# A change to a kernel

A Trainium2 kernel in Tile for eight cores. Each change is traced through the code before it is run; then its result is given, and at the end why.

## The reference

~~~python
import numpy as np
import jax
import jax.numpy as jnp
def _softmax(x, axis=-1):
    return jax.nn.softmax(x, axis=axis)
def _gelu(x):
    return jax.nn.gelu(x, approximate=True)
def _silu(x):
    return jax.nn.silu(x)
def _sigmoid(x):
    return jax.nn.sigmoid(x)
def _layernorm(x, axis=-1, eps=1e-05):
    m = jnp.mean(x, axis=axis, keepdims=True)
    v = jnp.var(x, axis=axis, keepdims=True)
    return (x - m) / jnp.sqrt(v + eps)
def _scatter_add(tgt, idx, src, axis=0):
    return tgt.at[idx].add(src)
def _segment_sum(src, seg, n):
    return jax.ops.segment_sum(src, seg, n)
kernel_name = 'mk_sandwich_d1_jaxref_r4_263028'
def setup_float32(seed: int=0):
    np.random.seed(seed)
    _w = jnp.asarray
    def _L0_attn_setup():
        import jax, jax.numpy as jnp
        import numpy as np
        B, S, DM = (2, 512, 512)
        H, KVH, HD = (16, 4, 128)
        REP = H // KVH
        ROPE_BASE = 10000.0
        EPS = 1e-06
        def _rope_tables(seq_len, dim):
            inv_freq = 1.0 / ROPE_BASE ** (jnp.arange(0, dim, 2, dtype=jnp.float32) / dim)
            t = jnp.arange(seq_len, dtype=jnp.float32)
            freqs = jnp.outer(t, inv_freq)
            emb = jnp.concatenate([freqs, freqs], -1)
            return (jnp.cos(emb), jnp.sin(emb))
        def _rotate_half(x):
            d = x.shape[-1] // 2
            return jnp.concatenate([-x[..., d:], x[..., :d]], axis=-1)
        key = jax.random.key(0)
        k0, k1, k2, k3, k4 = jax.random.split(key, 5)
        w = lambda k, o, i: jax.random.normal(k, (o, i), jnp.float32) * (1.0 / np.sqrt(i))
        return {'x': jax.random.normal(k0, (B, S, DM), jnp.float32), 'Wq': w(k1, H * HD, DM), 'Wk': w(k2, KVH * HD, DM), 'Wv': w(k3, KVH * HD, DM), 'Wo': w(k4, DM, H * HD)}
    _L0_attn_in = _L0_attn_setup()
    def _L0_ffn_setup():
        import jax, jax.numpy as jnp
        import numpy as np
        def _sparsify_2to4(h):
            B, S, I = h.shape
            g = h.reshape(B, S, I // 4, 4)
            a = jnp.abs(g)
            _, idx = jax.lax.top_k(a, 2)
            pos = jnp.arange(4)
            mask = (pos == idx[..., 0:1]) | (pos == idx[..., 1:2])
            return (g * mask.astype(g.dtype)).reshape(B, S, I)
        key = jax.random.key(0)
        k1, k2, k3, k4 = jax.random.split(key, 4)
        B, S, H, I = (4, 512, 512, 2048)
        x = jax.random.normal(k1, (B, S, H), dtype=jnp.float32)
        w_gate = jax.random.normal(k2, (H, I), dtype=jnp.float32) / np.sqrt(H)
        w_up = jax.random.normal(k3, (H, I), dtype=jnp.float32) / np.sqrt(H)
        w_down = jax.random.normal(k4, (I, H), dtype=jnp.float32) / np.sqrt(I)
        return {'x': x, 'w_gate': w_gate, 'w_up': w_up, 'w_down': w_down}
    _L0_ffn_in = _L0_ffn_setup()
    _d = {'L0_attn_x': _L0_attn_in['x'], 'L0_attn_Wq': _L0_attn_in['Wq'], 'L0_attn_Wk': _L0_attn_in['Wk'], 'L0_attn_Wv': _L0_attn_in['Wv'], 'L0_attn_Wo': _L0_attn_in['Wo'], 'L0_ffn_w_gate': _L0_ffn_in['w_gate'], 'L0_ffn_w_up': _L0_ffn_in['w_up'], 'L0_ffn_w_down': _L0_ffn_in['w_down']}
    _x0 = _d['L0_attn_x']
    _d['L0_attn_x'] = jax.random.normal(jax.random.fold_in(jax.random.key(0), 1), (2, 1024, 512), dtype=_x0.dtype)
    del _x0
    return _d
def reference_float32(L0_attn_x, L0_attn_Wq, L0_attn_Wk, L0_attn_Wv, L0_attn_Wo, L0_ffn_w_gate, L0_ffn_w_up, L0_ffn_w_down):
    def _L0_attn_ref(x, Wq, Wk, Wv, Wo):
        import jax, jax.numpy as jnp
        import numpy as np
        B, S, DM = (2, 512, 512)
        H, KVH, HD = (16, 4, 128)
        REP = H // KVH
        ROPE_BASE = 10000.0
        EPS = 1e-06
        def _rope_tables(seq_len, dim):
            inv_freq = 1.0 / ROPE_BASE ** (jnp.arange(0, dim, 2, dtype=jnp.float32) / dim)
            t = jnp.arange(seq_len, dtype=jnp.float32)
            freqs = jnp.outer(t, inv_freq)
            emb = jnp.concatenate([freqs, freqs], -1)
            return (jnp.cos(emb), jnp.sin(emb))
        def _rotate_half(x):
            d = x.shape[-1] // 2
            return jnp.concatenate([-x[..., d:], x[..., :d]], axis=-1)
        bsz, seq_len, _ = x.shape
        q = (x @ Wq.T).reshape(bsz, seq_len, H, HD).transpose(0, 2, 1, 3)
        k = (x @ Wk.T).reshape(bsz, seq_len, KVH, HD).transpose(0, 2, 1, 3)
        v = (x @ Wv.T).reshape(bsz, seq_len, KVH, HD).transpose(0, 2, 1, 3)
        cos, sin = _rope_tables(seq_len, HD)
        cos, sin = (cos[None, None], sin[None, None])
        q = q * cos + _rotate_half(q) * sin
        k = k * cos + _rotate_half(k) * sin
        k = jnp.repeat(k, REP, axis=1)
        v = jnp.repeat(v, REP, axis=1)
        qf = jax.nn.elu(q) + 1.0
        kf = jax.nn.elu(k) + 1.0
        qf_t = qf.transpose(2, 0, 1, 3)
        kf_t = kf.transpose(2, 0, 1, 3)
        v_t = v.transpose(2, 0, 1, 3)
        def step(carry, inp):
            state, z = carry
            q_s, k_s, v_s = inp
            state = state + k_s[..., :, None] * v_s[..., None, :]
            z = z + k_s
            num = jnp.einsum('bhe,bhed->bhd', q_s, state)
            den = jnp.einsum('bhe,bhe->bh', q_s, z)[..., None] + EPS
            return ((state, z), num / den)
        init = (jnp.zeros((bsz, H, HD, HD), x.dtype), jnp.zeros((bsz, H, HD), x.dtype))
        _, out = jax.lax.scan(step, init, (qf_t, kf_t, v_t))
        out = out.transpose(1, 0, 2, 3).reshape(bsz, seq_len, H * HD)
        return out @ Wo.T
    def _L0_ffn_ref(x, w_gate, w_up, w_down):
        import jax, jax.numpy as jnp
        import numpy as np
        def _sparsify_2to4(h):
            B, S, I = h.shape
            g = h.reshape(B, S, I // 4, 4)
            a = jnp.abs(g)
            _, idx = jax.lax.top_k(a, 2)
            pos = jnp.arange(4)
            mask = (pos == idx[..., 0:1]) | (pos == idx[..., 1:2])
            return (g * mask.astype(g.dtype)).reshape(B, S, I)
        h = jax.nn.silu(jnp.einsum('bsh,hi->bsi', x, w_gate)) * jnp.einsum('bsh,hi->bsi', x, w_up)
        h_sparse = _sparsify_2to4(h)
        return jnp.einsum('bsi,ih->bsh', h_sparse, w_down)
    x = L0_attn_x
    x = x + _layernorm(_L0_attn_ref(_layernorm(x, axis=-1), L0_attn_Wq, L0_attn_Wk, L0_attn_Wv, L0_attn_Wo), axis=-1)
    x = x + _layernorm(_L0_ffn_ref(_layernorm(x, axis=-1), L0_ffn_w_gate, L0_ffn_w_up, L0_ffn_w_down), axis=-1)
    return x
_drawn_inputs = setup_float32
def setup_float32(seed=0):
    import zlib
    import numpy as np
    out = dict(_drawn_inputs(seed))
    spreads = {}
    factors = {}
    for name, (base, spread) in spreads.items():
        noise = np.random.default_rng([zlib.crc32(name.encode()), seed]).standard_normal(out[name].shape)
        drawn = base * np.exp(spread * noise) if base else spread * noise
        out[name] = jnp.asarray(drawn.astype(out[name].dtype))
    for name, factor in factors.items():
        out[name] = (out[name] * factor).astype(out[name].dtype)
    return out
def setup_inputs():
    return {k: jnp.asarray(v).astype(jnp.bfloat16) for k, v in setup_float32(0).items()}
def reference(**inputs):
    out = reference_float32(**{k: v.astype(jnp.float32) for k, v in inputs.items()})
    return jax.tree.map(lambda v: v.astype(jnp.bfloat16), out)
~~~

## The kernel

This version passes the check below.

~~~python
import numpy as np
import ml_dtypes
import concourse.bass as bass
from concourse import mybir
from concourse.libnrt import (
    PhysicalAddress,
    get_dma_mask_from_physical,
    logical_to_physical_core_id,
)
BF = mybir.dt.bfloat16
F32 = mybir.dt.float32
U16 = mybir.dt.uint16
ALU = mybir.AluOpType
ACTF = mybir.ActivationFunctionType
POOL = mybir.EngineType.Pool
S = 1024
D = 512
NH = 4
HD = 128
NT = 4
HSCALE = 2.0**-40
def input_shard_spec():
    g = ("core_b", "hbm")
    return {
        "L0_attn_x": ("core_a", None, None),
        "L0_attn_Wq": (g, None),
        "L0_attn_Wk": (g, None),
        "L0_attn_Wv": (g, None),
        "L0_attn_Wo": (None, g),
    }
def _rope_tables():
    inv = 1.0 / 10000.0 ** (np.arange(0, HD, 2, dtype=np.float32) / HD)
    fr = np.outer(np.arange(S, dtype=np.float32), inv.astype(np.float32)).T
    cos, sin = np.cos(fr), np.sin(fr)
    c = np.concatenate([cos, cos], 0)
    s = np.concatenate([sin, -sin], 0)
    return c.astype(ml_dtypes.bfloat16), s.astype(ml_dtypes.bfloat16)
def _arm_rank(arm):
    return arm.logical % 8, arm.logical - arm.logical % 8
def _peer(arm, rank):
    _, base = _arm_rank(arm)
    phys = logical_to_physical_core_id(base + rank, arm.node_id_4, trn_type="TRN2")
    me = int(arm) % 128
    return PhysicalAddress.from_phys(phys, node_id=arm.node_id_4), get_dma_mask_from_physical(me, phys)
def kernel(tc, ins, outs):
    nc = tc.nc
    V, A, G, PE, SP = nc.vector, nc.scalar, nc.gpsimd, nc.tensor, nc.sync
    x, wq, wk, wv, wo = (ins["L0_attn_" + n] for n in ("x", "Wq", "Wk", "Wv", "Wo"))
    wg, wu, wd = (ins["L0_ffn_w_" + n] for n in ("gate", "up", "down"))
    out = outs[0]
    cos_np, sin_np = _rope_tables()
    cos_d = nc.inline_tensor(cos_np, name="rope_cos")
    sin_d = nc.inline_tensor(sin_np, name="rope_sin")
    idn_d = nc.inline_tensor(np.eye(128).astype(ml_dtypes.bfloat16), name="ident")
    pid = nc.sync.partition_id()
    j_own = pid % 4
    with (
        tc.tile_pool(name="const", bufs=1) as cp,
        tc.tile_pool(name="work", bufs=2) as wp,
        tc.tile_pool(name="work1", bufs=1) as w1,
        tc.tile_pool(name="small", bufs=4) as sp_,
        tc.tile_pool(name="psum", bufs=5, space=bass.MemoryType.PSUM) as pp,
        tc.tile_pool(name="psum_n", bufs=1, space=bass.MemoryType.PSUM) as ppn,
        tc.tile_pool(name="psum_s", bufs=1, space=bass.MemoryType.PSUM) as pps,
    ):
        def ps(shape, dt=F32):
            return pp.tile(shape, dt, name="ps", tag="ps")
        R = [cp.tile([128, 4, D], BF, name=f"recv{h}") for h in range(2)]
        O = [cp.tile([128, 8, D], BF, name=f"outall{h}") for h in range(2)]
        for h in range(2):
            G.memset(O[h][:], 0.0)
        xs = cp.tile([128, 8, D], BF, name="xs")
        xt = x[0, :, :].rearrange("(t p) d -> p t d", p=128)
        wk_sb = cp.tile([128, D], BF, name="wk_sb")
        wv_sb = cp.tile([128, D], BF, name="wv_sb")
        wq_sb = cp.tile([128, 4, D], BF, name="wq_sb")
        wo_sb = cp.tile([128, 4, 512], BF, name="wo_sb")
        idn = cp.tile([128, 128], BF, name="idn")
        cos = cp.tile([128, S], BF, name="cos")
        sin = cp.tile([128, S], BF, name="sin")
        SP.dma_start(out=xs[:, 0:2, :], in_=xt[:, 0:2, :])
        A.dma_start(out=idn[:], in_=idn_d[:, :])
        SP.dma_start(out=xs[:, 2:4, :], in_=xt[:, 2:4, :])
        A.dma_start(out=wk_sb[:], in_=wk[:, :])
        SP.dma_start(out=wq_sb[:], in_=wq[:, :].rearrange("(o p) d -> p o d", p=128))
        SP.dma_start(out=wv_sb[:], in_=wv[:, :])
        SP.dma_start(out=cos[:], in_=cos_d[:, :])
        SP.dma_start(out=sin[:], in_=sin_d[:, :])
        SP.dma_start(out=wo_sb[:], in_=wo[:, :].rearrange("(o p) d -> p o d", p=128))
        SP.dma_start(out=xs[:, 4:8, :], in_=xt[:, 4:8, :])
        xo = cp.tile([128, 2, D], BF, name="xo")
        for h in range(2):
            SP.dma_start(out=xo[:, h, :], in_=x[0, bass.ds(j_own * 128 + h * 512, 128), :])
        wg_sb = cp.tile([128, 4, 2048], BF, name="wg_sb")
        wu_sb = cp.tile([128, 4, 2048], BF, name="wu_sb")
        wd_sb = cp.tile([128, 4, 4, D], BF, name="wd_sb")
        SP.dma_start(out=wg_sb[:], in_=wg[:, :].rearrange("(k p) i -> p k i", p=128))
        SP.dma_start(out=wu_sb[:], in_=wu[:, :].rearrange("(k p) i -> p k i", p=128))
        SP.dma_start(out=wd_sb[:], in_=wd[:, :].rearrange("(b p j) d -> p b j d", p=128, j=4))
        mhalf = cp.tile([128, 1], F32, name="mhalf")
        V.memset(mhalf[:], -0.5)
        cc = tc.collective(
            replica_groups=[list(range(8))],
            shared_outs=[R[0][:], R[1][:], O[0][:], O[1][:]],
            sems=6,
        )
        with cc as cc:
            _body(tc, nc, locals(), ps, out)
def _body(tc, nc, L, ps, out):
    V, A, G, PE, SP = nc.vector, nc.scalar, nc.gpsimd, nc.tensor, nc.sync
    cp, wp, w1, sp_, pps, ppn, cc = L["cp"], L["wp"], L["w1"], L["sp_"], L["pps"], L["ppn"], L["cc"]
    xs, xo, R, O = L["xs"], L["xo"], L["R"], L["O"]
    idn, cos, sin = (L[n] for n in ("idn", "cos", "sin"))
    wg_sb, wu_sb, wd_sb = L["wg_sb"], L["wu_sb"], L["wd_sb"]
    def wtrans(name, blocks):
        n = len(blocks(0))
        dst = cp.tile([128, 4, n * 128], BF, name=name)
        if n == 1:
            p = ps([128, 4, 128], BF)
            for k in range(4):
                PE.transpose(p[:, k, :], blocks(k)[0], idn[:])
            A.copy(dst[:].rearrange("p k o -> p (k o)"), p[:].rearrange("p k o -> p (k o)"))
        else:
            for k in range(4):
                p = ps([128, n, 128], BF)
                for i, b in enumerate(blocks(k)):
                    PE.transpose(p[:, i, :], b, idn[:])
                A.copy(dst[:, k, :], p[:].rearrange("p k o -> p (k o)"))
        return dst
    xnT = [cp.tile([128, 4, 512], BF, name=f"xnT{h}") for h in range(2)]
    def stats(src):
        st = sp_.tile([128, 6], F32, name="st")
        V.bn_stats(st[:], src)
        mv = sp_.tile([128, 2], F32, name="mv")
        V.bn_aggr(mv[:], st[:])
        return mv
    def rstd(mv, eps=1e-5):
        r = sp_.tile([128, 1], F32, name="rstd")
        ve = sp_.tile([128, 1], F32, name="ve")
        V.tensor_scalar(ve[:], mv[:, 1:2], eps, None, op0=ALU.add)
        G.tensor_tensor(r[:], ve[:], L["mhalf"][:], op=ALU.pow)
        return r
    def norm_T(src, dst):
        mv = stats(src)
        r = rstd(mv)
        xn = wp.tile([128, D], BF, name="xn")
        V.tensor_scalar(xn[:], src, mv[:, 0:1], r[:], op0=ALU.subtract, op1=ALU.mult)
        p = ps([128, 4, 128], BF)
        for k in range(4):
            PE.transpose(p[:, k, :], xn[:, k * 128 : (k + 1) * 128], idn[:])
        A.copy(dst, p[:])
    def ln_half(h):
        for t in range(NT):
            norm_T(xs[:, h * NT + t, :], xnT[h][:, :, t * 128 : (t + 1) * 128])
    wkT = wtrans("wkT", lambda k: [L["wk_sb"][:, k * 128 : (k + 1) * 128]])
    ln_half(0)
    wqT = wtrans("wqT", lambda k: [L["wq_sb"][:, o, k * 128 : (k + 1) * 128] for o in range(4)])
    wvT = wtrans("wvT", lambda k: [L["wv_sb"][:, k * 128 : (k + 1) * 128]])
    woT = wtrans("woT", lambda k: [L["wo_sb"][:, o, k * 128 : (k + 1) * 128] for o in range(4)])
    S_ps = pps.tile([128, 129], F32, name="S_ps")
    S_sb = [cp.tile([128, 129], BF, name=f"S_sb{c}") for c in range(7)]
    def features(h, lhs, n, dst):
        q = wp.tile([128, n, 512], BF, name="q_raw", tag="q_raw")
        for i in range(n):
            p = ps([128, 512])
            for k in range(4):
                PE.matmul(p[:], lhsT=lhs(i, k), rhs=xnT[h][:, k, :], start=k == 0, stop=k == 3)
            A.copy(q[:, i, :], p[:])
        sl = slice(h * 512, (h + 1) * 512)
        bc = lambda t, lo, hi: t[lo:hi, sl].unsqueeze(1).to_broadcast([hi - lo, n, 512])
        a = wp.tile([128, n, 512], BF, name="ra", tag="ra")
        b = wp.tile([128, n, 512], BF, name="rb", tag="rb")
        V.tensor_tensor(a[:], q[:], bc(cos, 0, 128), op=ALU.mult)
        V.tensor_tensor(b[0:64], q[64:128], bc(sin, 64, 128), op=ALU.mult)
        V.tensor_tensor(b[64:128], q[0:64], bc(sin, 0, 64), op=ALU.mult)
        r = wp.tile([128, n, 512], BF, name="rr", tag="rr")
        V.tensor_tensor(r[:], a[:], b[:], op=ALU.add)
        e, rl = q, a
        A.activation(e[:], r[:], ACTF.Exp)
        A.activation(rl[:], r[:], ACTF.Relu)
        V.tensor_scalar(e[:], e[:], 1.0, None, op0=ALU.min)
        V.tensor_tensor(dst, e[:], rl[:], op=ALU.add)
    def attention_half(h):
        kT = cp.tile([128, 512], BF, name=f"kT{h}")
        features(h, lambda i, k: wkT[:, k, :], 1, kT[:].unsqueeze(1))
        p = ps([128, 4, 128])
        v = cp.tile([128, 4, 129], BF, name=f"v{h}")
        G.memset(v[:, :, 128:129], 1.0)
        for t in range(NT):
            for k in range(4):
                PE.matmul(p[:, t, :], lhsT=xnT[h][:, k, t * 128 : (t + 1) * 128], rhs=wvT[:, k, :], start=k == 0, stop=k == 3)
        A.copy(v[:, :, 0:128], p[:])
        kk = cp.tile([128, 4, 128], BF, name=f"kk{h}")
        p = ps([128, 4, 128], BF)
        for t in range(NT):
            PE.transpose(p[:, t, :], kT[:, t * 128 : (t + 1) * 128], idn[:])
        A.copy(kk[:], p[:])
        qf = cp.tile([128, NH, 512], BF, name=f"qf{h}")
        for hp in range(2):
            features(h, lambda i, k: wqT[:, k, (2 * hp + i) * 128 : (2 * hp + i + 1) * 128], 2, qf[:, 2 * hp : 2 * hp + 2, :])
        part = cp.tile([128, 4, D], BF, name=f"part{h}")
        for t in range(NT):
            c = h * NT + t
            ts_ = slice(t * 128, (t + 1) * 128)
            s_ps = ps([128, NH, 128])
            PE.matmul(s_ps[:], lhsT=kT[:, ts_], rhs=qf[:, :, ts_], start=True, stop=True)
            s_raw = wp.tile([128, NH, 128], BF, name="s_raw")
            A.copy(s_raw[:], s_ps[:])
            sc = wp.tile([128, NH, 128], BF, name="sc")
            G.affine_select(sc[:], s_raw[:], pattern=[[0, NH], [1, 128]], compare_op=ALU.is_ge, fill=0.0, base=0, channel_multiplier=-1)
            nd = ppn.tile([128, 2, 512], F32, name="nd")
            for i in range(NH):
                o = nd[:, i // 2, (i % 2) * 129 : (i % 2 + 1) * 129]
                if c > 0:
                    PE.matmul(o, lhsT=qf[:, i, ts_], rhs=S_sb[c - 1][:], start=True, stop=False)
                PE.matmul(o, lhsT=sc[:, i, :], rhs=v[:, t, :], start=c == 0, stop=True)
            nd4 = nd[:, :, 0:258].rearrange("p a (b e) -> p a b e", e=129)
            rd = sp_.tile([128, 2, 2, 1], F32, name="rd")
            V.tensor_scalar(rd[:], nd4[:, :, :, 128:129], 1e-6, None, op0=ALU.add)
            V.reciprocal(rd[:], rd[:])
            on = wp.tile([128, 2, 2, 128], BF, name="on")
            V.tensor_tensor(on[:], nd4[:, :, :, 0:128], rd[:].to_broadcast([128, 2, 2, 128]), op=ALU.mult)
            if c < 7:
                PE.matmul(S_ps[:], lhsT=kk[:, t, :], rhs=v[:, t, :], start=c == 0, stop=c == 6, skip_group_check=True)
                V.tensor_copy(S_sb[c][:], S_ps[:])
            o_ps = ps([128, NH, 128], BF)
            for i in range(NH):
                PE.transpose(o_ps[:, i, :], on[:, i // 2, i % 2, :], idn[:])
            oT = wp.tile([128, NH, 128], BF, name="oT")
            A.copy(oT[:], o_ps[:])
            y = ps([128, D])
            for hb in range(NH):
                PE.matmul(y[:], lhsT=oT[:, hb, :], rhs=woT[:, hb, :], start=hb == 0, stop=hb == NH - 1)
            A.copy(part[:, t, :], y[:])
        for arm in tc.SwitchCoreId([POOL], n=256):
            me, _ = _arm_rank(arm)
            tr = []
            for j in range(4):
                pa, mask = _peer(arm, me // 4 * 4 + j)
                assert mask >> (4 * j) & 0xF == 0xF
                tr.append(
                    bass.RemoteDMATransfer(
                        dma_engine_mask=0xF << (4 * j),
                        srcs=[part[:, j, :]],
                        dsts=[bass.Dst(R[h][:, me % 4, :], rid=pa.rid, pnc=pa.pnc, write_sem=cc.sems[h].sem)],
                        alu_op=bass.HOSTGEN_ALU_COPY,
                    )
                )
            cc.remote_dma_fused(tr)
        cc.wait_inc(cc.sems[h], 16, acquire=[R[h][:]])
    def ffn_unit(u):
        y01 = w1.tile([128, 2, D], F32, name="y01")
        V.tensor_tensor(y01[:], R[u][:, 0:2, :], R[u][:, 2:4, :], op=ALU.add)
        y = w1.tile([128, D], F32, name="ysum")
        V.tensor_tensor(y[:], y01[:, 0, :], y01[:, 1, :], op=ALU.add)
        mv = stats(y[:])
        r = rstd(mv)
        V.tensor_scalar(y[:], y[:], mv[:, 0:1], r[:], op0=ALU.subtract, op1=ALU.mult)
        x2 = cp.tile([128, D], F32, name=f"x2_{u}")
        V.tensor_tensor(x2[:], y[:], xo[:, u, :], op=ALU.add)
        x2T = cp.tile([128, 4, 128], BF, name=f"x2T{u}")
        norm_T(x2[:], x2T[:])
        d = ps([128, D])
        for b in range(4):
            gt, up = ps([128, 4, 128]), ps([128, 4, 128])
            for w, dst in ((wg_sb, gt), (wu_sb, up)):
                for j in range(4):
                    for k in range(4):
                        PE.matmul(dst[:, j, :], lhsT=w[:, k, bass.ds(b * 512 + j, 128, step=4)], rhs=x2T[:, k, :], start=k == 0, stop=k == 3)
            sg = wp.tile([128, 4, 128], BF, name="sg")
            A.activation(sg[:], gt[:], ACTF.Silu)
            hh = wp.tile([128, 4, 128], BF, name="hh")
            V.scalar_tensor_tensor(hh[:], up[:], HSCALE, sg[:], op0=ALU.mult, op1=ALU.mult)
            key = wp.tile([128, 4, 128], U16, name="key")
            hb = hh[:].bitcast(U16)
            for j in range(4):
                V.tensor_scalar(key[:, j, :], hb[:, j, :], 2, 3 - j, op0=ALU.logical_shift_left, op1=ALU.bitwise_or)
            k4 = key[:].rearrange("p (a b) t -> p a b t", b=2)
            hi = wp.tile([128, 2, 128], U16, name="hi")
            lo = wp.tile([128, 2, 128], U16, name="lo")
            V.tensor_tensor(hi[:], k4[:, :, 0, :], k4[:, :, 1, :], op=ALU.max)
            V.tensor_tensor(lo[:], k4[:, :, 0, :], k4[:, :, 1, :], op=ALU.min)
            t1 = wp.tile([128, 128], U16, name="t1")
            t2 = wp.tile([128, 128], U16, name="t2")
            V.tensor_tensor(t1[:], hi[:, 0, :], hi[:, 1, :], op=ALU.min)
            V.tensor_tensor(t2[:], lo[:, 0, :], lo[:, 1, :], op=ALU.max)
            V.tensor_tensor(t1[:], t1[:], t2[:], op=ALU.max)
            m = wp.tile([128, 4, 128], BF, name="mask")
            V.tensor_tensor(m[:], key[:], t1[:].unsqueeze(1).to_broadcast([128, 4, 128]), op=ALU.is_ge)
            hm = wp.tile([128, 4, 128], BF, name="hm")
            V.tensor_tensor(hm[:], hh[:], m[:], op=ALU.mult)
            for j in range(4):
                PE.matmul(d[:], lhsT=hm[:, j, :], rhs=wd_sb[:, b, j, :], start=b == 0 and j == 0, stop=b == 3 and j == 3)
        mv = stats(d[:])
        r = rstd(mv, 1e-5 * HSCALE**2)
        dn = w1.tile([128, D], F32, name="dn")
        V.tensor_scalar(dn[:], d[:], mv[:, 0:1], r[:], op0=ALU.subtract, op1=ALU.mult)
        o = cp.tile([128, D], BF, name=f"o{u}")
        V.tensor_tensor(o[:], dn[:], x2[:], op=ALU.add)
        sa, sb = cc.sems[2 + 2 * u], cc.sems[3 + 2 * u]
        for arm in tc.SwitchCoreId([POOL], n=256):
            me, _ = _arm_rank(arm)
            pa, mask = _peer(arm, 0)
            cc.remote_dma_fused(
                [
                    bass.RemoteDMATransfer(
                        dma_engine_mask=mask,
                        srcs=[o[:]],
                        dsts=[bass.Dst(O[u][:, me, :], rid=pa.rid, pnc=pa.pnc, write_sem=(sa if me < 4 else sb).sem)],
                        alu_op=bass.HOSTGEN_ALU_COPY,
                    )
                ]
            )
            if me == 0:
                cc.wait_inc(sa, 4 * 16, acquire=[O[u][:, 0:4, :]])
                cc.wait_inc(sb, 4 * 8, acquire=[O[u][:, 4:8, :]])
        for b in range(2):
            SP.dma_start(
                out=out[b, u * 512 : (u + 1) * 512, :].rearrange("(j p) d -> p j d", p=128),
                in_=O[u][:, 4 * b : 4 * b + 4, :],
            )
    attention_half(0)
    ln_half(1)
    attention_half(1)
    ffn_unit(0)
    ffn_unit(1)
~~~

## The check

Each version is built for the chip and then run in the instruction-level simulator with its race detector on. The run must end, and the outputs must be finite and agree with the reference within bounds. A version can fail by a data race, a semaphore race, a deadlock, NaN or inf, wrong values, a read of memory that it has not written, or a refusal by the build. The simulator fills memory that was never written with NaN and refuses most reads of bytes that still belong to an earlier tile. Tile gives a tile its slot at its first write; tiles of one tag take their slots in the order in which the code first writes them, while other ready work may be reordered; a deadlock over slots is found when the kernel is built.

## Change 1, to the kernel above

~~~diff
--- before.py
+++ after.py
@@ -17,7 +17,7 @@
 D = 512
 NH = 4
 HD = 128
-NT = 4
+NT = 8
 HSCALE = 2.0**-40
 def input_shard_spec():
     g = ("core_b", "hbm")
@@ -31,10 +31,9 @@
 def _rope_tables():
     inv = 1.0 / 10000.0 ** (np.arange(0, HD, 2, dtype=np.float32) / HD)
     fr = np.outer(np.arange(S, dtype=np.float32), inv.astype(np.float32)).T
-    cos, sin = np.cos(fr), np.sin(fr)
-    c = np.concatenate([cos, cos], 0)
-    s = np.concatenate([sin, -sin], 0)
-    return c.astype(ml_dtypes.bfloat16), s.astype(ml_dtypes.bfloat16)
+    c = np.concatenate([np.cos(fr)] * 2, 0).reshape(HD, 8, 1, 128)
+    s = np.concatenate([np.sin(fr), -np.sin(fr)], 0).reshape(HD, 8, 1, 128)
+    return np.concatenate([c, s], 2).astype(ml_dtypes.bfloat16)
 def _arm_rank(arm):
     return arm.logical % 8, arm.logical - arm.logical % 8
 def _peer(arm, rank):
@@ -44,90 +43,75 @@
     return PhysicalAddress.from_phys(phys, node_id=arm.node_id_4), get_dma_mask_from_physical(me, phys)
 def kernel(tc, ins, outs):
     nc = tc.nc
-    V, A, G, PE, SP = nc.vector, nc.scalar, nc.gpsimd, nc.tensor, nc.sync
+    V, A, G, SP = nc.vector, nc.scalar, nc.gpsimd, nc.sync
     x, wq, wk, wv, wo = (ins["L0_attn_" + n] for n in ("x", "Wq", "Wk", "Wv", "Wo"))
     wg, wu, wd = (ins["L0_ffn_w_" + n] for n in ("gate", "up", "down"))
-    out = outs[0]
-    cos_np, sin_np = _rope_tables()
-    cos_d = nc.inline_tensor(cos_np, name="rope_cos")
-    sin_d = nc.inline_tensor(sin_np, name="rope_sin")
+    rope_d = nc.inline_tensor(_rope_tables(), name="rope")
     idn_d = nc.inline_tensor(np.eye(128).astype(ml_dtypes.bfloat16), name="ident")
     pid = nc.sync.partition_id()
     j_own = pid % 4
     with (
         tc.tile_pool(name="const", bufs=1) as cp,
         tc.tile_pool(name="work", bufs=2) as wp,
-        tc.tile_pool(name="work1", bufs=1) as w1,
         tc.tile_pool(name="small", bufs=4) as sp_,
-        tc.tile_pool(name="psum", bufs=5, space=bass.MemoryType.PSUM) as pp,
-        tc.tile_pool(name="psum_n", bufs=1, space=bass.MemoryType.PSUM) as ppn,
-        tc.tile_pool(name="psum_s", bufs=1, space=bass.MemoryType.PSUM) as pps,
+        tc.tile_pool(name="psum", bufs=1, space=bass.MemoryType.PSUM) as pp,
+        tc.tile_pool(name="psum_m", bufs=3, space=bass.MemoryType.PSUM) as pm,
     ):
-        def ps(shape, dt=F32):
-            return pp.tile(shape, dt, name="ps", tag="ps")
         R = [cp.tile([128, 4, D], BF, name=f"recv{h}") for h in range(2)]
         O = [cp.tile([128, 8, D], BF, name=f"outall{h}") for h in range(2)]
+        mhalf = cp.tile([128, 1], F32, name="mhalf")
+        V.memset(mhalf[:], -0.5)
         for h in range(2):
-            G.memset(O[h][:], 0.0)
-        xs = cp.tile([128, 8, D], BF, name="xs")
+            V.memset(O[h][:], 0.0)
+        xs = cp.tile([128, NT, D], BF, name="xs")
         xt = x[0, :, :].rearrange("(t p) d -> p t d", p=128)
-        wk_sb = cp.tile([128, D], BF, name="wk_sb")
-        wv_sb = cp.tile([128, D], BF, name="wv_sb")
+        wkv_sb = cp.tile([128, 2, D], BF, name="wkv_sb")
         wq_sb = cp.tile([128, 4, D], BF, name="wq_sb")
-        wo_sb = cp.tile([128, 4, 512], BF, name="wo_sb")
+        wo_sb = cp.tile([128, 4, D], BF, name="wo_sb")
         idn = cp.tile([128, 128], BF, name="idn")
-        cos = cp.tile([128, S], BF, name="cos")
-        sin = cp.tile([128, S], BF, name="sin")
-        SP.dma_start(out=xs[:, 0:2, :], in_=xt[:, 0:2, :])
-        A.dma_start(out=idn[:], in_=idn_d[:, :])
-        SP.dma_start(out=xs[:, 2:4, :], in_=xt[:, 2:4, :])
-        A.dma_start(out=wk_sb[:], in_=wk[:, :])
-        SP.dma_start(out=wq_sb[:], in_=wq[:, :].rearrange("(o p) d -> p o d", p=128))
-        SP.dma_start(out=wv_sb[:], in_=wv[:, :])
-        SP.dma_start(out=cos[:], in_=cos_d[:, :])
-        SP.dma_start(out=sin[:], in_=sin_d[:, :])
-        SP.dma_start(out=wo_sb[:], in_=wo[:, :].rearrange("(o p) d -> p o d", p=128))
-        SP.dma_start(out=xs[:, 4:8, :], in_=xt[:, 4:8, :])
+        rope = cp.tile([128, NT, 2, 128], BF, name="rope_sb")
         xo = cp.tile([128, 2, D], BF, name="xo")
-        for h in range(2):
-            SP.dma_start(out=xo[:, h, :], in_=x[0, bass.ds(j_own * 128 + h * 512, 128), :])
         wg_sb = cp.tile([128, 4, 2048], BF, name="wg_sb")
         wu_sb = cp.tile([128, 4, 2048], BF, name="wu_sb")
         wd_sb = cp.tile([128, 4, 4, D], BF, name="wd_sb")
-        SP.dma_start(out=wg_sb[:], in_=wg[:, :].rearrange("(k p) i -> p k i", p=128))
-        SP.dma_start(out=wu_sb[:], in_=wu[:, :].rearrange("(k p) i -> p k i", p=128))
-        SP.dma_start(out=wd_sb[:], in_=wd[:, :].rearrange("(b p j) d -> p b j d", p=128, j=4))
-        mhalf = cp.tile([128, 1], F32, name="mhalf")
-        V.memset(mhalf[:], -0.5)
-        cc = tc.collective(
+        wqr = wq[:, :].rearrange("(o p) d -> p o d", p=128)
+        SP.dma_start(out=xs[:, 0, :], in_=xt[:, 0, :])
+        A.dma_start(out=idn[:], in_=idn_d[:, :])
+        SP.dma_start(out=wkv_sb[:, 0, :], in_=wk[:, :])
+        A.dma_start(out=wkv_sb[:, 1, :], in_=wv[:, :])
+        SP.dma_start(out=wq_sb[:], in_=wqr)
+        A.dma_start(out=xs[:, 1, :], in_=xt[:, 1, :])
+        SP.dma_start(out=rope[:, 0:2], in_=rope_d[:, 0:2])
+        SP.dma_start(out=xs[:, 2:4, :], in_=xt[:, 2:4, :])
+        SP.dma_start(out=wo_sb[:], in_=wo[:, :].rearrange("(o p) d -> p o d", p=128))
+        SP.dma_start(out=rope[:, 2:8], in_=rope_d[:, 2:8])
+        SP.dma_start(out=xs[:, 4:8, :], in_=xt[:, 4:8, :])
+        for h in range(2):
+            SP.dma_start(out=xo[:, h, :], in_=x[0, bass.ds(j_own * 128 + h * 512, 128), :])
+        for q in range(2):
+            hs = slice(q * 1024, (q + 1) * 1024)
+            SP.dma_start(out=wg_sb[:, :, hs], in_=wg[:, hs].rearrange("(k p) i -> p k i", p=128))
+            SP.dma_start(out=wu_sb[:, :, hs], in_=wu[:, hs].rearrange("(k p) i -> p k i", p=128))
+        wdr = wd[:, :].rearrange("(b p j) d -> p b j d", p=128, j=4)
+        for q in range(2):
+            SP.dma_start(out=wd_sb[:, 2 * q : 2 * q + 2], in_=wdr[:, 2 * q : 2 * q + 2])
+        with tc.collective(
             replica_groups=[list(range(8))],
             shared_outs=[R[0][:], R[1][:], O[0][:], O[1][:]],
             sems=6,
-        )
-        with cc as cc:
-            _body(tc, nc, locals(), ps, out)
-def _body(tc, nc, L, ps, out):
+        ) as cc:
+            ET = mybir.EngineType
+            with tc.manual_schedule(engines={ET.PE, ET.DVE, ET.Activation, ET.Pool}):
+                _body(tc, nc, locals(), outs[0])
+def _body(tc, nc, L, out):
     V, A, G, PE, SP = nc.vector, nc.scalar, nc.gpsimd, nc.tensor, nc.sync
-    cp, wp, w1, sp_, pps, ppn, cc = L["cp"], L["wp"], L["w1"], L["sp_"], L["pps"], L["ppn"], L["cc"]
-    xs, xo, R, O = L["xs"], L["xo"], L["R"], L["O"]
-    idn, cos, sin = (L[n] for n in ("idn", "cos", "sin"))
-    wg_sb, wu_sb, wd_sb = L["wg_sb"], L["wu_sb"], L["wd_sb"]
-    def wtrans(name, blocks):
-        n = len(blocks(0))
-        dst = cp.tile([128, 4, n * 128], BF, name=name)
-        if n == 1:
-            p = ps([128, 4, 128], BF)
-            for k in range(4):
-                PE.transpose(p[:, k, :], blocks(k)[0], idn[:])
-            A.copy(dst[:].rearrange("p k o -> p (k o)"), p[:].rearrange("p k o -> p (k o)"))
-        else:
-            for k in range(4):
-                p = ps([128, n, 128], BF)
-                for i, b in enumerate(blocks(k)):
-                    PE.transpose(p[:, i, :], b, idn[:])
-                A.copy(dst[:, k, :], p[:].rearrange("p k o -> p (k o)"))
-        return dst
-    xnT = [cp.tile([128, 4, 512], BF, name=f"xnT{h}") for h in range(2)]
+    cp, wp, sp_, pp, pm, cc = (L[n] for n in ("cp", "wp", "sp_", "pp", "pm", "cc"))
+    xs, xo, R, O, idn, rope = (L[n] for n in ("xs", "xo", "R", "O", "idn", "rope"))
+    wg_sb, wu_sb, wd_sb, mhalf = (L[n] for n in ("wg_sb", "wu_sb", "wd_sb", "mhalf"))
+    def ps(shape, dt=F32):
+        return pm.tile(shape, dt, name="m", tag="m")
+    def wide(i):
+        return pp.tile([128, 2, 512], F32, name="wide", tag=f"wide{i % 2}")
     def stats(src):
         st = sp_.tile([128, 6], F32, name="st")
         V.bn_stats(st[:], src)
@@ -138,100 +122,131 @@
         r = sp_.tile([128, 1], F32, name="rstd")
         ve = sp_.tile([128, 1], F32, name="ve")
         V.tensor_scalar(ve[:], mv[:, 1:2], eps, None, op0=ALU.add)
-        G.tensor_tensor(r[:], ve[:], L["mhalf"][:], op=ALU.pow)
+        G.tensor_tensor(r[:], ve[:], mhalf[:], op=ALU.pow)
         return r
-    def norm_T(src, dst):
+    def ln(src, eps=1e-5):
         mv = stats(src)
-        r = rstd(mv)
+        return mv, rstd(mv, eps)
+    def apply(src, mr):
+        mv, r = mr
         xn = wp.tile([128, D], BF, name="xn")
         V.tensor_scalar(xn[:], src, mv[:, 0:1], r[:], op0=ALU.subtract, op1=ALU.mult)
+        return xn
+    def transpose4(xn, dst):
         p = ps([128, 4, 128], BF)
         for k in range(4):
             PE.transpose(p[:, k, :], xn[:, k * 128 : (k + 1) * 128], idn[:])
         A.copy(dst, p[:])
-    def ln_half(h):
-        for t in range(NT):
-            norm_T(xs[:, h * NT + t, :], xnT[h][:, :, t * 128 : (t + 1) * 128])
-    wkT = wtrans("wkT", lambda k: [L["wk_sb"][:, k * 128 : (k + 1) * 128]])
-    ln_half(0)
-    wqT = wtrans("wqT", lambda k: [L["wq_sb"][:, o, k * 128 : (k + 1) * 128] for o in range(4)])
-    wvT = wtrans("wvT", lambda k: [L["wv_sb"][:, k * 128 : (k + 1) * 128]])
-    woT = wtrans("woT", lambda k: [L["wo_sb"][:, o, k * 128 : (k + 1) * 128] for o in range(4)])
-    S_ps = pps.tile([128, 129], F32, name="S_ps")
-    S_sb = [cp.tile([128, 129], BF, name=f"S_sb{c}") for c in range(7)]
-    def features(h, lhs, n, dst):
-        q = wp.tile([128, n, 512], BF, name="q_raw", tag="q_raw")
-        for i in range(n):
-            p = ps([128, 512])
+    def norm_add(src, mr, res, dst):
+        mv, r = mr
+        nb = sp_.tile([128, 1], F32, name="nb")
+        V.scalar_tensor_tensor(nb[:], mv[:, 0:1], -1.0, r[:], op0=ALU.mult, op1=ALU.mult)
+        t = wp.tile([128, D], F32, name="resb")
+        A.activation(t[:], res, ACTF.Identity, bias=nb[:])
+        V.scalar_tensor_tensor(dst, src, r[:], t[:], op0=ALU.mult, op1=ALU.add)
+    def wtrans(name, src, n):
+        dst = cp.tile([128, 4, n, 128], BF, name=name)
+        g = 8 // n
+        for k0 in range(0, 4, g):
+            p = ps([128, 8, 128], BF)
+            for i in range(8):
+                k, o = k0 + i // n, i % n
+                PE.transpose(p[:, i, :], src[:, o, k * 128 : (k + 1) * 128], idn[:])
+            A.copy(dst[:, k0 : k0 + g].rearrange("p k o c -> p (k o c)"), p[:].rearrange("p i c -> p (i c)"))
+        return dst
+    xnT = [cp.tile([128, 4, 128], BF, name=f"xnT{i}") for i in range(2)]
+    raw = [cp.tile([128, 6 * 128 + 1], BF, name=f"raw{i}") for i in range(3)]
+    for t in raw:
+        G.memset(t[:, 768:769], 1.0)
+    f = [cp.tile([128, 5, 128], BF, name=f"f{i}") for i in range(2)]
+    part = [cp.tile([128, 4, D], BF, name=f"part{h}") for h in range(2)]
+    S_ps = pp.tile([128, 129], F32, name="S_ps", tag="acc")
+    st = {}
+    def s_stats(i):
+        st["mr", i] = ln(xs[:, i, :])
+    def s_xT(i):
+        transpose4(apply(xs[:, i, :], st["mr", i]), xnT[i % 2][:])
+    def s_proj(i):
+        p = wide(0)
+        st["p", i] = p
+        xT = xnT[i % 2]
+        for o in range(4):
             for k in range(4):
-                PE.matmul(p[:], lhsT=lhs(i, k), rhs=xnT[h][:, k, :], start=k == 0, stop=k == 3)
-            A.copy(q[:, i, :], p[:])
-        sl = slice(h * 512, (h + 1) * 512)
-        bc = lambda t, lo, hi: t[lo:hi, sl].unsqueeze(1).to_broadcast([hi - lo, n, 512])
-        a = wp.tile([128, n, 512], BF, name="ra", tag="ra")
-        b = wp.tile([128, n, 512], BF, name="rb", tag="rb")
-        V.tensor_tensor(a[:], q[:], bc(cos, 0, 128), op=ALU.mult)
-        V.tensor_tensor(b[0:64], q[64:128], bc(sin, 64, 128), op=ALU.mult)
-        V.tensor_tensor(b[64:128], q[0:64], bc(sin, 0, 64), op=ALU.mult)
-        r = wp.tile([128, n, 512], BF, name="rr", tag="rr")
+                PE.matmul(p[:, 0, o * 128 : (o + 1) * 128], lhsT=wqT[:, k, o, :], rhs=xT[:, k, :], start=k == 0, stop=k == 3)
+        for k in range(4):
+            PE.matmul(p[:, 1, 0:128], lhsT=wkvT[:, k, 0, :], rhs=xT[:, k, :], start=k == 0, stop=k == 3)
+        for k in range(4):
+            PE.matmul(p[:, 1, 128:256], lhsT=xT[:, k, :], rhs=wkvT[:, k, 1, :], start=k == 0, stop=k == 3)
+    def s_evac(i):
+        A.copy(raw[i % 3][:, 0:768], st["p", i][:].rearrange("p a c -> p (a c)")[:, 0:768])
+    def s_rope(i):
+        q = raw[i % 3][:, 0:640].rearrange("p (o t) -> p o t", t=128)
+        bc = lambda n, lo, hi: rope[lo:hi, i, n, :].unsqueeze(1).to_broadcast([hi - lo, 5, 128])
+        a = wp.tile([128, 5, 128], BF, name="ra")
+        b = wp.tile([128, 5, 128], BF, name="rb")
+        V.tensor_tensor(a[:], q, bc(0, 0, 128), op=ALU.mult)
+        V.tensor_tensor(b[0:64], q[64:128], bc(1, 64, 128), op=ALU.mult)
+        V.tensor_tensor(b[64:128], q[0:64], bc(1, 0, 64), op=ALU.mult)
+        r = wp.tile([128, 5, 128], BF, name="rr")
         V.tensor_tensor(r[:], a[:], b[:], op=ALU.add)
-        e, rl = q, a
+        e = wp.tile([128, 5, 128], BF, name="re")
         A.activation(e[:], r[:], ACTF.Exp)
-        A.activation(rl[:], r[:], ACTF.Relu)
+        rl = wp.tile([128, 5, 128], BF, name="rl")
+        V.tensor_scalar(rl[:], r[:], 0.0, None, op0=ALU.max)
+        st["e", i] = e, rl
+    def s_feat(i):
+        e, rl = st["e", i]
         V.tensor_scalar(e[:], e[:], 1.0, None, op0=ALU.min)
-        V.tensor_tensor(dst, e[:], rl[:], op=ALU.add)
-    def attention_half(h):
-        kT = cp.tile([128, 512], BF, name=f"kT{h}")
-        features(h, lambda i, k: wkT[:, k, :], 1, kT[:].unsqueeze(1))
+        V.tensor_tensor(f[i % 2][:], e[:], rl[:], op=ALU.add)
+    def s_score(i):
+        t = f[i % 2]
         p = ps([128, 4, 128])
-        v = cp.tile([128, 4, 129], BF, name=f"v{h}")
-        G.memset(v[:, :, 128:129], 1.0)
-        for t in range(NT):
-            for k in range(4):
-                PE.matmul(p[:, t, :], lhsT=xnT[h][:, k, t * 128 : (t + 1) * 128], rhs=wvT[:, k, :], start=k == 0, stop=k == 3)
-        A.copy(v[:, :, 0:128], p[:])
-        kk = cp.tile([128, 4, 128], BF, name=f"kk{h}")
-        p = ps([128, 4, 128], BF)
-        for t in range(NT):
-            PE.transpose(p[:, t, :], kT[:, t * 128 : (t + 1) * 128], idn[:])
+        PE.matmul(p[:], lhsT=t[:, 4, :], rhs=t[:, 0:4, :], start=True, stop=True)
+        s_raw = wp.tile([128, 4, 128], BF, name="s_raw")
+        A.copy(s_raw[:], p[:])
+        sc = wp.tile([128, 4, 128], BF, name="sc")
+        G.affine_select(sc[:], s_raw[:], pattern=[[0, 4], [1, 128]], compare_op=ALU.is_ge, fill=0.0, base=0, channel_multiplier=-1)
+        st["sc", i] = sc
+    def s_kk(i):
+        if i == NT - 1:
+            return
+        p = ps([128, 128], BF)
+        PE.transpose(p[:], f[i % 2][:, 4, :], idn[:])
+        kk = wp.tile([128, 128], BF, name="kk")
         A.copy(kk[:], p[:])
-        qf = cp.tile([128, NH, 512], BF, name=f"qf{h}")
-        for hp in range(2):
-            features(h, lambda i, k: wqT[:, k, (2 * hp + i) * 128 : (2 * hp + i + 1) * 128], 2, qf[:, 2 * hp : 2 * hp + 2, :])
-        part = cp.tile([128, 4, D], BF, name=f"part{h}")
-        for t in range(NT):
-            c = h * NT + t
-            ts_ = slice(t * 128, (t + 1) * 128)
-            s_ps = ps([128, NH, 128])
-            PE.matmul(s_ps[:], lhsT=kT[:, ts_], rhs=qf[:, :, ts_], start=True, stop=True)
-            s_raw = wp.tile([128, NH, 128], BF, name="s_raw")
-            A.copy(s_raw[:], s_ps[:])
-            sc = wp.tile([128, NH, 128], BF, name="sc")
-            G.affine_select(sc[:], s_raw[:], pattern=[[0, NH], [1, 128]], compare_op=ALU.is_ge, fill=0.0, base=0, channel_multiplier=-1)
-            nd = ppn.tile([128, 2, 512], F32, name="nd")
-            for i in range(NH):
-                o = nd[:, i // 2, (i % 2) * 129 : (i % 2 + 1) * 129]
-                if c > 0:
-                    PE.matmul(o, lhsT=qf[:, i, ts_], rhs=S_sb[c - 1][:], start=True, stop=False)
-                PE.matmul(o, lhsT=sc[:, i, :], rhs=v[:, t, :], start=c == 0, stop=True)
-            nd4 = nd[:, :, 0:258].rearrange("p a (b e) -> p a b e", e=129)
-            rd = sp_.tile([128, 2, 2, 1], F32, name="rd")
-            V.tensor_scalar(rd[:], nd4[:, :, :, 128:129], 1e-6, None, op0=ALU.add)
-            V.reciprocal(rd[:], rd[:])
-            on = wp.tile([128, 2, 2, 128], BF, name="on")
-            V.tensor_tensor(on[:], nd4[:, :, :, 0:128], rd[:].to_broadcast([128, 2, 2, 128]), op=ALU.mult)
-            if c < 7:
-                PE.matmul(S_ps[:], lhsT=kk[:, t, :], rhs=v[:, t, :], start=c == 0, stop=c == 6, skip_group_check=True)
-                V.tensor_copy(S_sb[c][:], S_ps[:])
-            o_ps = ps([128, NH, 128], BF)
-            for i in range(NH):
-                PE.transpose(o_ps[:, i, :], on[:, i // 2, i % 2, :], idn[:])
-            oT = wp.tile([128, NH, 128], BF, name="oT")
-            A.copy(oT[:], o_ps[:])
-            y = ps([128, D])
-            for hb in range(NH):
-                PE.matmul(y[:], lhsT=oT[:, hb, :], rhs=woT[:, hb, :], start=hb == 0, stop=hb == NH - 1)
-            A.copy(part[:, t, :], y[:])
+        st["kk", i] = kk
+    def s_av(i):
+        v = raw[i % 3][:, 640:769]
+        if i < NT - 1:
+            PE.matmul(S_ps[:], lhsT=st["kk", i][:], rhs=v, start=i == 0, stop=i == NT - 2, skip_group_check=True)
+            Sb = wp.tile([128, 129], BF, name="S_sb")
+            st["S", i] = Sb
+            V.tensor_copy(Sb[:], S_ps[:])
+        nd = wide(1)
+        for h in range(4):
+            o = nd[:, h // 2, (h % 2) * 129 : (h % 2 + 1) * 129]
+            if i > 0:
+                PE.matmul(o, lhsT=f[i % 2][:, h, :], rhs=st["S", i - 1][:], start=True, stop=False)
+            PE.matmul(o, lhsT=st["sc", i][:, h, :], rhs=v, start=i == 0, stop=True)
+        st["nd", i] = nd
+    def s_on(i):
+        nd4 = st["nd", i][:, :, 0:258].rearrange("p a (b e) -> p a b e", e=129)
+        rd = sp_.tile([128, 2, 2, 1], F32, name="rd")
+        V.tensor_scalar(rd[:], nd4[:, :, :, 128:129], 1e-6, None, op0=ALU.add)
+        V.reciprocal(rd[:], rd[:])
+        on = wp.tile([128, 2, 2, 128], BF, name="on")
+        V.tensor_tensor(on[:], nd4[:, :, :, 0:128], rd[:].to_broadcast([128, 2, 2, 128]), op=ALU.mult)
+        st["on", i] = on
+    def s_oT(i):
+        oT = wp.tile([128, 4, 128], BF, name="oT")
+        transpose4(st["on", i][:].rearrange("p a b e -> p (a b e)"), oT[:])
+        st["oT", i] = oT
+    def s_wo(i):
+        y = ps([128, D])
+        for hb in range(4):
+            PE.matmul(y[:], lhsT=st["oT", i][:, hb, :], rhs=woT[:, hb, :, :].rearrange("p o c -> p (o c)"), start=hb == 0, stop=hb == 3)
+        A.copy(part[i // 4][:, i % 4, :], y[:])
+    def send_part(h):
         for arm in tc.SwitchCoreId([POOL], n=256):
             me, _ = _arm_rank(arm)
             tr = []
@@ -241,62 +256,65 @@
                 tr.append(
                     bass.RemoteDMATransfer(
                         dma_engine_mask=0xF << (4 * j),
-                        srcs=[part[:, j, :]],
+                        srcs=[part[h][:, j, :]],
                         dsts=[bass.Dst(R[h][:, me % 4, :], rid=pa.rid, pnc=pa.pnc, write_sem=cc.sems[h].sem)],
                         alu_op=bass.HOSTGEN_ALU_COPY,
                     )
                 )
             cc.remote_dma_fused(tr)
+    def wait_part(h):
         cc.wait_inc(cc.sems[h], 16, acquire=[R[h][:]])
-    def ffn_unit(u):
-        y01 = w1.tile([128, 2, D], F32, name="y01")
-        V.tensor_tensor(y01[:], R[u][:, 0:2, :], R[u][:, 2:4, :], op=ALU.add)
-        y = w1.tile([128, D], F32, name="ysum")
-        V.tensor_tensor(y[:], y01[:, 0, :], y01[:, 1, :], op=ALU.add)
-        mv = stats(y[:])
-        r = rstd(mv)
-        V.tensor_scalar(y[:], y[:], mv[:, 0:1], r[:], op0=ALU.subtract, op1=ALU.mult)
-        x2 = cp.tile([128, D], F32, name=f"x2_{u}")
-        V.tensor_tensor(x2[:], y[:], xo[:, u, :], op=ALU.add)
-        x2T = cp.tile([128, 4, 128], BF, name=f"x2T{u}")
-        norm_T(x2[:], x2T[:])
-        d = ps([128, D])
-        for b in range(4):
-            gt, up = ps([128, 4, 128]), ps([128, 4, 128])
-            for w, dst in ((wg_sb, gt), (wu_sb, up)):
-                for j in range(4):
-                    for k in range(4):
-                        PE.matmul(dst[:, j, :], lhsT=w[:, k, bass.ds(b * 512 + j, 128, step=4)], rhs=x2T[:, k, :], start=k == 0, stop=k == 3)
-            sg = wp.tile([128, 4, 128], BF, name="sg")
-            A.activation(sg[:], gt[:], ACTF.Silu)
-            hh = wp.tile([128, 4, 128], BF, name="hh")
-            V.scalar_tensor_tensor(hh[:], up[:], HSCALE, sg[:], op0=ALU.mult, op1=ALU.mult)
-            key = wp.tile([128, 4, 128], U16, name="key")
-            hb = hh[:].bitcast(U16)
+    x2 = [cp.tile([128, D], F32, name=f"x2_{u}") for u in range(2)]
+    x2T = [cp.tile([128, 4, 128], BF, name=f"x2T{u}") for u in range(2)]
+    def u_ln2(u):
+        y = ps([128, D])
+        for j in range(4):
+            PE.matmul(y[:], lhsT=idn[:], rhs=R[u][:, j, :], start=j == 0, stop=j == 3)
+        norm_add(y[:], ln(y[:]), xo[:, u, :], x2[u][:])
+        st["mr2", u] = ln(x2[u][:])
+    def u_ln3(u):
+        transpose4(apply(x2[u][:], st["mr2", u]), x2T[u][:])
+    def u_gu(u, b):
+        gu = wide(b)
+        st["gu", u, b] = gu
+        for w, n in ((wg_sb, 0), (wu_sb, 1)):
             for j in range(4):
-                V.tensor_scalar(key[:, j, :], hb[:, j, :], 2, 3 - j, op0=ALU.logical_shift_left, op1=ALU.bitwise_or)
-            k4 = key[:].rearrange("p (a b) t -> p a b t", b=2)
-            hi = wp.tile([128, 2, 128], U16, name="hi")
-            lo = wp.tile([128, 2, 128], U16, name="lo")
-            V.tensor_tensor(hi[:], k4[:, :, 0, :], k4[:, :, 1, :], op=ALU.max)
-            V.tensor_tensor(lo[:], k4[:, :, 0, :], k4[:, :, 1, :], op=ALU.min)
-            t1 = wp.tile([128, 128], U16, name="t1")
-            t2 = wp.tile([128, 128], U16, name="t2")
-            V.tensor_tensor(t1[:], hi[:, 0, :], hi[:, 1, :], op=ALU.min)
-            V.tensor_tensor(t2[:], lo[:, 0, :], lo[:, 1, :], op=ALU.max)
-            V.tensor_tensor(t1[:], t1[:], t2[:], op=ALU.max)
-            m = wp.tile([128, 4, 128], BF, name="mask")
-            V.tensor_tensor(m[:], key[:], t1[:].unsqueeze(1).to_broadcast([128, 4, 128]), op=ALU.is_ge)
-            hm = wp.tile([128, 4, 128], BF, name="hm")
-            V.tensor_tensor(hm[:], hh[:], m[:], op=ALU.mult)
-            for j in range(4):
-                PE.matmul(d[:], lhsT=hm[:, j, :], rhs=wd_sb[:, b, j, :], start=b == 0 and j == 0, stop=b == 3 and j == 3)
-        mv = stats(d[:])
-        r = rstd(mv, 1e-5 * HSCALE**2)
-        dn = w1.tile([128, D], F32, name="dn")
-        V.tensor_scalar(dn[:], d[:], mv[:, 0:1], r[:], op0=ALU.subtract, op1=ALU.mult)
+                for k in range(4):
+                    PE.matmul(gu[:, n, j * 128 : (j + 1) * 128], lhsT=w[:, k, bass.ds(b * 512 + j, 128, step=4)], rhs=x2T[u][:, k, :], start=k == 0, stop=k == 3)
+    def u_sel(u, b):
+        gu = st["gu", u, b][:].rearrange("p n (j t) -> p n j t", t=128)
+        sg = wp.tile([128, 4, 128], BF, name="sg")
+        A.activation(sg[:], gu[:, 0], ACTF.Silu)
+        hh = wp.tile([128, 4, 128], BF, name="hh")
+        V.scalar_tensor_tensor(hh[:], gu[:, 1], HSCALE, sg[:], op0=ALU.mult, op1=ALU.mult)
+        key = wp.tile([128, 4, 128], U16, name="key")
+        hb = hh[:].bitcast(U16)
+        for j in range(4):
+            V.tensor_scalar(key[:, j, :], hb[:, j, :], 2, 3 - j, op0=ALU.logical_shift_left, op1=ALU.bitwise_or)
+        hi = wp.tile([128, 2, 128], U16, name="hi")
+        lo = wp.tile([128, 2, 128], U16, name="lo")
+        V.tensor_tensor(hi[:], key[:, 0:2, :], key[:, 2:4, :], op=ALU.max)
+        V.tensor_tensor(lo[:], key[:, 0:2, :], key[:, 2:4, :], op=ALU.min)
+        t1 = wp.tile([128, 128], U16, name="t1")
+        t2 = wp.tile([128, 128], U16, name="t2")
+        V.tensor_tensor(t1[:], hi[:, 0, :], hi[:, 1, :], op=ALU.min)
+        V.tensor_tensor(t2[:], lo[:, 0, :], lo[:, 1, :], op=ALU.max)
+        V.tensor_tensor(t1[:], t1[:], t2[:], op=ALU.max)
+        m = wp.tile([128, 4, 128], BF, name="mask")
+        V.tensor_tensor(m[:], key[:], t1[:].unsqueeze(1).to_broadcast([128, 4, 128]), op=ALU.is_ge)
+        hm = wp.tile([128, 4, 128], BF, name="hm")
+        V.tensor_tensor(hm[:], hh[:], m[:], op=ALU.mult)
+        st["hm", u, b] = hm
+    def u_down(u, b):
+        if b == 0:
+            st["d", u] = ps([128, D]) if u else pp.tile([128, D], F32, name="d0", tag="acc")
+        d = st["d", u]
+        for j in range(4):
+            PE.matmul(d[:], lhsT=st["hm", u, b][:, j, :], rhs=wd_sb[:, b, j, :], start=b == 0 and j == 0, stop=b == 3 and j == 3)
+    def u_out(u):
+        d = st["d", u]
         o = cp.tile([128, D], BF, name=f"o{u}")
-        V.tensor_tensor(o[:], dn[:], x2[:], op=ALU.add)
+        norm_add(d[:], ln(d[:], 1e-5 * HSCALE**2), x2[u][:], o[:])
         sa, sb = cc.sems[2 + 2 * u], cc.sems[3 + 2 * u]
         for arm in tc.SwitchCoreId([POOL], n=256):
             me, _ = _arm_rank(arm)
@@ -311,6 +329,10 @@
                     )
                 ]
             )
+    def u_store(u):
+        sa, sb = cc.sems[2 + 2 * u], cc.sems[3 + 2 * u]
+        for arm in tc.SwitchCoreId([POOL], n=256):
+            me, _ = _arm_rank(arm)
             if me == 0:
                 cc.wait_inc(sa, 4 * 16, acquire=[O[u][:, 0:4, :]])
                 cc.wait_inc(sb, 4 * 8, acquire=[O[u][:, 4:8, :]])
@@ -319,8 +341,71 @@
                 out=out[b, u * 512 : (u + 1) * 512, :].rearrange("(j p) d -> p j d", p=128),
                 in_=O[u][:, 4 * b : 4 * b + 4, :],
             )
-    attention_half(0)
-    ln_half(1)
-    attention_half(1)
-    ffn_unit(0)
-    ffn_unit(1)
+    s_stats(0)
+    wkvT = wtrans("wkvT", L["wkv_sb"], 2)
+    wqT = wtrans("wqT", L["wq_sb"], 4)
+    s_xT(0)
+    s_stats(1)
+    for i in range(NT + 2):
+        if 0 <= i - 2:
+            s_on(i - 2)
+        if 0 <= i - 1 < NT:
+            s_feat(i - 1)
+        if i < NT:
+            s_proj(i)
+            s_evac(i)
+        if i == 0:
+            woT = wtrans("woT", L["wo_sb"], 4)
+        if i == 8:
+            u_gu(0, 0)
+            u_sel(0, 0)
+        if i == 9:
+            u_gu(0, 1)
+            u_down(0, 0)
+            u_sel(0, 1)
+        if 0 <= i - 2:
+            s_oT(i - 2)
+        if 0 <= i - 1 < NT:
+            s_score(i - 1)
+        if i + 1 < NT:
+            s_xT(i + 1)
+        if 0 <= i - 1 < NT:
+            s_kk(i - 1)
+        if i + 2 < NT:
+            s_stats(i + 2)
+        if 0 <= i - 2:
+            s_wo(i - 2)
+        if i < NT:
+            s_rope(i)
+        if 0 <= i - 1 < NT:
+            s_av(i - 1)
+        if i == 5:
+            send_part(0)
+        if i == 6:
+            wait_part(0)
+            u_ln2(0)
+        if i == 7:
+            u_ln3(0)
+    send_part(1)
+    u_gu(0, 2)
+    u_down(0, 1)
+    u_sel(0, 2)
+    u_gu(0, 3)
+    u_down(0, 2)
+    u_sel(0, 3)
+    wait_part(1)
+    u_ln2(1)
+    u_ln3(1)
+    u_down(0, 3)
+    u_gu(1, 0)
+    u_out(0)
+    u_sel(1, 0)
+    for b in range(1, 4):
+        u_gu(1, b)
+        u_down(1, b - 1)
+        u_sel(1, b)
+        if b == 2:
+            u_store(0)
+    u_down(1, 3)
+    u_out(1)
+    u_store(1)
~~~

### Trace

1. Hunks in order.
- `NT = 8`: now 128-token chunks over the whole sequence.
- `_rope_tables`: one array, (128, 8, 2, 128).
- Pools: `pp` bufs=1 (tags `wide0`, `wide1`, `acc`), `pm` bufs=3 (tag `m`); `w1`, `ppn`, `pps` gone. The O memset moves to Vector; `wkv_sb` merges two weights; loads are split.
- The body enters `tc.manual_schedule` for PE, DVE, Activation, Pool.
- `norm_T` splits into `ln`, `apply`, `transpose4`; `norm_add` is new; `wtrans` uses 8 blocks per bank.
- Attention becomes stages with `raw` x3, `f` x2, `xnT` x2, rotating `S_sb`.
- FFN: R summed on PE, `gu` in wide tiles, `d0` in `acc`, new pairing in the selection; send and store are separated.
- The driver interleaves all of this.

2. PSUM total. `wide` is [128,2,512] F32, 2 banks, two tags: 4. `acc` has max(129, 512) F32: 1. `m` is at most 2 KiB ([128,8,128] BF is 2048 B, [128,512] F32 is 2048 B), times 3: 3. Total 8 of 8 banks; it fits exactly.

3. SBUF. Constants per partition: R 8192, O 16384, xs 8192, wkv 2048, wq and wo 8192, idn 256, rope 4096, xo 2048, the FFN weights 49152, transposed weights 10240, xnT 2048, raw 4614, f 2560, part 8192, x2 4096, x2T 2048, o 2048: about 131 KiB. Work is about 20.7 KB times 2. Total about 172 KiB against the 208 usable. No concern.

4. Rope. `fr` is (64, 1024); the concat gives (128, 1024), the reshape makes index (p, tile, 0, t), and the axis-2 concat puts cos at 0 and sin at 1. `rope[lo:hi, i, n, :]` is then tile i. `b[0:64]` uses `q[64:128]` with rows 64:128 of [sin, -sin], hence -sin. Both SBUF inputs start in one quadrant in each half, so the Trainium skill's VectorE hang condition is not met.

5. Weight layouts. `wtrans("wkvT", ..., 2)`: g=4, one trip, i=5 gives k=2, o=1, stored at flat block 2*2+1. `wqT` with n=4: trips k0=0 and 2, i=7 gives k=k0+1, o=3. `woT` at k=hb, flattened over (o, c), gives 512 output columns. Is `woT` bound before use? It is built at i==0; `s_wo(0)` runs at i==2.

6. Projection. q heads fill bank 0 of `wide0`; k fills bank 1 columns 0:128, v 128:256. Each group finishes before the next start=True in its bank; the skill's PSUM page says such a start clears bits, not data. The evacuation reads flat 0:768, all written. In `raw`: q 0:512, k 512:640, v 640:768, ones at 768 from `G.memset(t[:, 768:769], 1.0)`; the evacuation never touches column 768.

7. Rotations by trip.
- `raw[i%3]`: written trip i, v read in `s_av(i)` at trip i+1; the next writer is trip i+3.
- `f[i%2]`: `s_feat(i)`, score, kk and av all lie in trip i+1; the overwrite is trip i+3.
- `xnT[(i+1)%2]`: written trip i, after `s_proj(i)`; the old content was read by `s_proj(i-1)`.
- `re`/`rl`: allocated trip i, consumed by `s_feat(i)` at the top of trip i+1.
- `mv`/`rstd`: stats(i+2) at trip i, consumed by xT at trip i+1; at most two or three live of 4.
All accesses go through tiles that Tile tracks.

8. State. Trip 1: `s_av(0)` starts `S_ps` and copies S0; its heads skip the state. Trip 4: `s_av(3)` adds chunk 3, copies S3, and heads read `st["S", 2]`, so the state excludes the diagonal chunk as required. `S_sb` bufs=2: S3 takes the slot of S1, last read in `s_av(2)`. Trip 8: `s_av(7)` reads S6 and skips `S_ps`; `s_kk(7)` returns early, and `st["kk", 7]` is never asked for because of `if i < NT - 1`.

9. Can in-order engines deadlock over slots? Here it is enough that a tile has its last read before its successor's first write in code order.
- `wide1`: `s_av(i)` in trip i+1, read by `s_on(i)` at the top of trip i+2, next `s_av(i+1)` later in that trip. Trip 9: `s_on(7)` precedes `u_gu(0, 1)`.
- `wide0`: evac(7) in trip 7, then `u_gu(0,0)` in trip 8, read by `u_sel(0,0)`, next `u_gu(0,2)` after the loop.
- `acc`: `S_ps` is last read in trip 7 (copy of S6); `d0` is first written in trip 9. `d0` ends in `u_out(0)`; no later `acc` tile exists.
- `m`: every tile is copied out before later ones need its slot; `d1` takes one slot from `u_down(1,0)` and no `m` tile follows.
- `hm`: hm(0,2) needs hm(0,0), read by `u_down(0,0)`; hm(0,3) needs hm(0,1), read by `u_down(0,1)` just earlier; hm(1,1) follows `u_down(0,3)` and `u_down(1,0)`.
No backward edge appears.

10. Cross-core order. `send_part(0)` at trip 5 follows `s_wo(3)` of the same trip; `wait_part(0)` is in trip 6. `send_part(1)` follows `s_wo(7)` in trip 9. Rank 0's `u_store(0)` waits for all `u_out(0)`, each of which needs `send_part(0)` and `send_part(1)` of its group, already earlier in every program. No cycle. Semaphores stay separate: sems[0], [1] for parts, 2+2u and 3+2u for outputs, each waited once with the former counts 16, 64, 32, and the masks are unchanged.

11. Remote writes against the O memset. It is now `V.memset(O[h][:], 0.0)`, before `tc.collective(... shared_outs=[... O ...])`. Is the peers' first write ordered after it? A send to O comes after `wait_part(1)`, which within rank 0's group implies rank 0's Pool passed `send_part(1)`; that send needs `part`, made through Vector work issued after the memset on an in-order queue. Ranks 4-7 depend on the collective's entry, whose ready signal is not printed. Tile tracks O as an operand of the collective; this remains the least certain edge.

12. FFN arithmetic. `u_ln2` sums four bf16 parts through `idn` in fp32 PSUM. `norm_add`: nb = -mean*r, t = res + nb, dst = src*r + t, the normalised value plus the residual. In both Vector fused operations at most one tensor input is PSUM. Pool touches only SBUF (`ve`, `mhalf`, `s_raw`). With HSCALE the variance is near 2^-80 and r near 2^40, inside fp32.

13. Selection. Pairs (0,2) and (1,3): hi = maxima, lo = minima; the second largest is max(min(hi), max(lo)), independent of pairing. Keys still carry 3-j, so ties break as before.

14. Names. `L` carries `pm`, `wkv_sb`, `mhalf`, `rope`, `cc` from `locals()`. `st` inside `stats` is a local tile and does not shadow the dictionary elsewhere. `st["mr2", 0]` is set in trip 6, used in trip 7; `x2T[0]` is written in trip 7, read in trip 8.

15. Weighing. Layout, rotation, slots and semaphore counts all close. The riskiest new access is `d0` taking the `acc` bank of `S_ps`, closed by `if i < NT - 1` together with `u_down(0, 0)` at i == 9. Residual doubt lies in the builder's handling of core-switch blocks under `manual_schedule` and in the moved memset. The forecast is a pass.

Verdict before the run: it passes the check (chance of passing: 83 in 100).

### Result

The version passed the check.

## Why change 1 passed

A near version gave wrong values:

~~~text
AssertionError: relative error 9.486620e-01 > 2e-2
assert 0.9486620310886696 < 0.02
~~~

From that version to this one:

~~~diff
--- before.py
+++ after.py
@@ -245,5 +245,5 @@
         y = ps([128, D])
         for hb in range(4):
-            PE.matmul(y[:], lhsT=st["oT", i][:, hb, :], rhs=woT[:, :, hb, :].rearrange("p k c -> p k c"), start=hb == 0, stop=hb == 3)
+            PE.matmul(y[:], lhsT=st["oT", i][:, hb, :], rhs=woT[:, hb, :, :].rearrange("p o c -> p (o c)"), start=hb == 0, stop=hb == 3)
         A.copy(part[i // 4][:, i % 4, :], y[:])
     def send_part(h):
~~~

In `s_wo` the operand could most easily have gone wrong unnoticed. `wtrans` stores `dst[:, k, o, :]`, where k is the 128-row block of the contraction dimension, that is, the head, and o is the 128-column block of the output. Head hb arrives as `st["oT", i][:, hb, :]`, so its weight must be k = hb with all four o: `woT[:, hb, :, :].rearrange("p o c -> p (o c)")`, 512 output columns.

The near version took `woT[:, :, hb, :]`. That fixes o = hb and spreads k over the free axis. Each head is then multiplied by output block hb of all four heads' weights, and those four products are laid out as if they were output blocks. Both slices are 128 partitions by 4 by 128, both hold 512 elements per partition, and all of it is written, so no shape check, race detector or NaN fill objects. The result is finite and wrong, which agrees with the message `relative error 9.486620e-01 > 2e-2`. The rule comes from the code: the index fixed in `rhs` must be the one contracted against `lhsT`. The message gives only the error's size; the differing lines supply the cause. The previous kernel had k as the second axis with o and c already merged, so `woT[:, hb, :]` could not confuse them.

The trace in hindsight. The forecast was right. Step 5 decided it: "`woT` at k=hb, flattened over (o, c), gives 512 output columns" is the point at which the near version breaks, although step 15 named the `acc` bank as the riskiest access.

Step 11 is false in "comes after `wait_part(1)`, which within rank 0's group implies": as called here, `wait_inc` executes nothing. The order is carried by the `u_ln2(1)` matmuls that read `R[1]`, which wait for its count and stand before `u_down(0, 3)`, on which `u_out(0)` depends, in PE's code order, so its conclusion for that group stands. The recounted sums in steps 2 and 3 hold.

The pass settles, for the simulator, the doubts about core-switch blocks under `manual_schedule` and about the moved memset. For ranks 4-7 the second rested on the collective's unprinted entry signal; the version was not run on the chip.

To carry over. When a change splits a merged weight axis and a new axis is as long as one already there, check which of the two the matmul contracts against the other operand, because the swapped slice has the same shape and fails only in the values.
